# A change to a kernel

A Trainium2 kernel in raw Bass. Each change is traced through the code before it is run; then its result is given, and at the end why.

## The inputs

The reference program's inputs, by name, type and shape:

~~~text
x: float32 [6250, 256]
src: int32 [100000]
dst: int32 [100000]
edge_weight: float32 [100000]
L0_gnn_W_weight: float32 [256, 256]
L0_gnn_W_bias: float32 [256]
L0_ffn_W_ih: float32 [1024, 256]
L0_ffn_W_hh: float32 [1024, 256]
L0_ffn_b_ih: float32 [1024]
L0_ffn_b_hh: float32 [1024]
L0_ffn_W_lin: float32 [2, 256]
L0_ffn_b_lin: float32 [2]
L0_ffn_fw_att: float32 [1, 256]
L0_ffn_bw_att: float32 [1, 256]
~~~

## The kernel

This version passes the check below.

~~~python
from contextlib import ExitStack
import concourse.bass as bass
from concourse import mybir
N, D, E = 6250, 256, 100000
P = 128
G4 = 4 * D
EP, EC = 125, 800
NB = -(-N // P)
LASTB = N - (NB - 1) * P
TILES = (E + NB * (P - 1)) // P + 1
TU = 10
TILES = -(-TILES // TU) * TU
SEGS, SEGL = 125, 50
WARM = 74
SU = 16
CH = 160
NCH = EC // CH
XPR = WARM + N + WARM + SEGL
TOL = 2.0 ** -19
EPS = 1e-5
CLOSED = -1.0e4
def build(nc, A, out, slow_sweeps=SEGS - 1, tol=TOL):
    f32, i32, u8 = mybir.dt.float32, mybir.dt.int32, mybir.dt.uint8
    u32 = mybir.dt.uint32
    bf16 = mybir.dt.bfloat16
    ALU = mybir.AluOpType
    ACT = mybir.ActivationFunctionType
    AX = mybir.AxisListType
    ds = bass.ds
    RMAX = bass.bass_isa.ReduceOp.max
    sup_d = nc.dram_tensor("support_scratch", [NB * P, D], f32).ap()
    rec_d = nc.dram_tensor("record_scratch", [P * TILES, 3], f32).ap()
    xp_d = nc.dram_tensor("gate_input_scratch", [XPR, G4], f32).ap()
    x1_d = nc.dram_tensor("x1_scratch", [NB * P, D], f32).ap()
    with ExitStack() as ctx:
        def sb(name, shape, dt=f32):
            return ctx.enter_context(nc.sbuf_tensor(name, shape, dt))
        def pb(name, shape, dt=f32):
            return ctx.enter_context(nc.psum_tensor(name, shape, dt))
        def sem(name):
            return ctx.enter_context(nc.semaphore(name))
        big_a = sb("big_a", [P, NB + 1, D])
        big_b = sb("big_b", [P, NB + 1, D])
        big_c = sb("big_c", [P, NB + 1, D])
        consts = sb("consts_sb", [P, 5, P])
        ident, iota, before, shift, ones = (consts[:, i, :] for i in range(5))
        w_gnn = sb("w_gnn", [P, 2, D])
        b_gnn = sb("b_gnn", [P, D])
        w_ih = sb("w_ih", [P, 2, G4])
        b_ih = sb("b_ih_sb", [P, G4])
        b_hh = sb("b_hh_sb", [P, G4])
        w_lin = sb("w_lin", [P, 2, D])
        b_lin = sb("b_lin", [P, 2])
        fw = sb("fw", [P, D])
        bw = sb("bw", [P, D])
        records = sb("records", [P, TILES, 3])
        recs = records[:].rearrange("p t k -> p (t k)")[0:EP, 0:EC * 3].rearrange("p (c k) -> p c k", k=3)
        rec2 = records[:]
        posf = sb("posf", [EP, EC])
        cum = sb("cum", [EP, CH])
        cnt = sb("cnt", [EP, NB])
        pos0 = sb("pos0", [EP, NB])
        tot = sb("tot", [P, NB])
        tot_i = sb("tot_i", [P, NB], i32)
        tiles_f = sb("tiles_f", [P, NB])
        ends = sb("ends", [P, NB])
        ends_col = sb("ends_col", [NB, 1])
        table = sb("table", [1, TILES], i32)
        stg_i = sb("stg_i", [EP, 2, SU // 2], u32)
        stg_r = sb("stg_r", [EP, 2, SU // 2, 3])
        stg_g = sb("stg_g", [P, 2, TU // 2], u32)
        stg_w = sb("stg_w", [P, 2, TU // 2, 2])
        sums = sb("sums", [P, NB])
        var = sb("var", [P, NB])
        rstd = sb("rstd", [P, NB])
        tmp = sb("tmp", [P, NB])
        xn = sb("xn", [P, 2, D])
        xt = sb("xt", [P, 2, 2, P])
        pr = sb("pr", [P, 2, G4])
        gmax = sb("gmax", [P, 1])
        gall = sb("gall", [P, 1])
        flag = sb("flag", [1, 1], i32)
        spare = big_c[:].rearrange("p b f -> p (b f)")
        taken = {"rank": 0, "gather": 0, "lstm": 0}
        def part(stage, shape, dt=f32):
            size = 1
            for n in shape[1:]:
                size *= n
            at = taken[stage]
            taken[stage] += size
            view = spare[0:shape[0], at:at + size]
            if dt != f32:
                view = view.bitcast(dt)
            if len(shape) == 3:
                view = view.rearrange("p (a b) -> p a b", a=shape[1])
            return view
        src_sb = part("rank", [EP, EC], i32)
        dst_sb = part("rank", [EP, EC], i32)
        bk_i = part("rank", [EP, EC], i32)
        pos_i = part("rank", [EP, EC], i32)
        w_sb = part("rank", [EP, EC])
        bk = part("rank", [EP, EC])
        mask = part("rank", [EP, EC // 4]).bitcast(u8)
        bk_c = part("rank", [EP, CH])
        pos_c = part("rank", [EP, CH])
        mask_c = part("rank", [EP, CH // 4]).bitcast(u8)
        tile_iota = part("rank", [NB, TILES])
        tile_ge = part("rank", [NB, TILES])
        table_f = part("rank", [1, TILES])
        rows = part("gather", [P, TU, D])
        oneh = part("gather", [P, TU, P])
        w_hh = part("lstm", [P, 2, G4])
        xp = part("lstm", [SEGS, 2, G4])
        h_s = part("lstm", [SEGS, 2, D])
        c_s = part("lstm", [SEGS, 2, D])
        start = part("lstm", [SEGS, 2, D])
        gap = part("lstm", [P, 2, D])
        h_t = part("lstm", [P, 2, SEGS])
        act_g, act_i, act_f, act_o, act_c = (part("lstm", [SEGS, D]) for _ in range(5))
        late = records[:].rearrange("p t k -> p (t k)")
        run, diff, base, ig, fc = (late[0:SEGS, i * D:(i + 1) * D] for i in range(5))
        logit = late[0:SEGS, 5 * D:5 * D + 2 * SEGL].rearrange("p (a b) -> p a b", a=2)
        gate = late[0:SEGS, 6 * D:6 * D + SEGL]
        hs = big_a[0:SEGS, 0:SEGL, :]
        x1s = big_b[0:SEGS, 0:SEGL, :]
        wr = big_c[0:SEGS, 0:SEGL, :]
        bank = [pb(f"bank{i}", [P, 512]) for i in range(8)]
        load_w = sem("load_weights")
        load_r = sem("load_recurrent_weights")
        load_c = sem("load_constants")
        load_e = sem("load_edges")
        load_x = sem("load_x")
        zeroed = sem("zeroed")
        rec_zero = sem("records_zeroed")
        v = sem("vector_chain")
        counted = sem("edges_counted")
        prefixed = sem("counts_prefixed")
        ends_r = sem("bucket_ends_ready")
        ends_t = sem("ends_transposed")
        ge_done = sem("tile_compare_done")
        table_s = sem("tile_blocks_summed")
        table_r = sem("tile_table_ready")
        placed = sem("edges_placed")
        staged = sem("scatter_staged")
        scat = [sem(f"scattered{i}") for i in range(2)]
        go = sem("gpsimd_may_issue")
        dgo = sem("vector_may_loop")
        rec_l = sem("records_loaded")
        gst = sem("gather_staged")
        gat = [sem(f"gathered{i}") for i in range(TU)]
        oh_r = sem("onehot_ready")
        prod = sem("tile_product_done")
        added = sem("tile_added")
        var_r = sem("variance_ready")
        sq = sem("sqrt_done")
        cdone = sem("rows_centred")
        xn_r = sem("normalised_ready")
        xt_p = sem("transposed_in_psum")
        xt_r = sem("transposed_ready")
        pj = sem("projected")
        pr_r = sem("projection_copied")
        st0 = [sem(f"projection_stored{i}") for i in range(2)]
        xn_r2 = sem("normalised2_ready")
        xt_p2 = sem("transposed2_in_psum")
        xt_r2 = sem("transposed2_ready")
        pj2 = sem("projected2")
        pr_r2 = sem("projection2_copied")
        st2 = [sem(f"projection2_stored{i}") for i in range(2)]
        x1_r = sem("x1_ready")
        x1_st = sem("x1_stored")
        x1_ld = sem("x1_by_segment_loaded")
        pad_r = sem("pad_rows_ready")
        pad_s = sem("pad_rows_stored")
        xp_l = [sem(f"gate_input_loaded{i}") for i in range(2)]
        inj = sem("gate_input_in_psum")
        gi_r = sem("gates_gi_ready")
        f_r = sem("gate_f_ready")
        o_r = sem("gate_o_ready")
        a_gi = sem("act_gi_done")
        a_f = sem("act_f_done")
        a_o = sem("act_o_done")
        a_c = sem("tanh_c_done")
        s_m = sem("state_products_done")
        s_c = sem("c_ready")
        s_h = sem("h_ready")
        t_p = sem("h_transposed_in_psum")
        t_r = sem("h_transposed_ready")
        kept = sem("h_kept")
        shf = sem("state_shifted")
        gapd = sem("gap_measured")
        gapa = sem("gap_over_all")
        flg = sem("flag_ready")
        shs = sem("shift_copied")
        fin = sem("lstm_finished")
        segt = sem("segment_totals_ready")
        segp = sem("segment_prefix_done")
        res = sem("result_ready")
        out_s = sem("result_stored")
        block = ctx.enter_context(nc.Block())
        STEPS = WARM + SEGL
        TSLOW = STEPS + slow_sweeps * SEGL
        @block.sync
        def _(sp):
            sp.dma_start(src_sb, A["src"].rearrange("(p c) -> p c", p=EP)).then_inc(load_e, 16)
            sp.dma_start(dst_sb, A["dst"].rearrange("(p c) -> p c", p=EP)).then_inc(load_e, 16)
            sp.dma_start(w_sb, A["edge_weight"].rearrange("(p c) -> p c", p=EP)).then_inc(load_e, 16)
            sp.dma_start(consts[:], A["consts"].rearrange("k p f -> p k f")).then_inc(load_c, 16)
            sp.dma_start(tile_iota, A["tile_iota"].partition_broadcast(NB)).then_inc(load_c, 16)
            sp.wait_ge(zeroed, 1)
            sp.dma_start(big_a[:, 0:NB - 1, :], A["x"][0:(NB - 1) * P, :].rearrange("(b p) f -> p b f", p=P)
                         ).then_inc(load_x, 16)
            sp.dma_start(big_a[0:LASTB, NB - 1, :], A["x"][(NB - 1) * P:N, :]).then_inc(load_x, 16)
            sp.wait_ge(zeroed, 2)
            sp.dma_start(rec_d.rearrange("(p t) k -> p (t k)", p=P),
                         rec2.rearrange("p t k -> p (t k)")).then_inc(rec_zero, 16)
            for k, (name, tile) in enumerate([("w_gnn", w_gnn), ("w_ih", w_ih)]):
                sp.dma_start(tile[:], A[name].rearrange("(k p) f -> p k f", p=P)).then_inc(load_w, 16)
            sp.dma_start(b_gnn[:], A["b_gnn"].partition_broadcast(P)).then_inc(load_w, 16)
            sp.dma_start(b_ih[:], A["b_ih"].partition_broadcast(P)).then_inc(load_w, 16)
            sp.dma_start(b_hh[:], A["b_hh"].partition_broadcast(P)).then_inc(load_w, 16)
            for l in range(2):
                sp.dma_start(w_lin[:, l, :], A["w_lin"][l, :].partition_broadcast(P)).then_inc(load_w, 16)
            sp.dma_start(b_lin[:], A["b_lin"].partition_broadcast(P)).then_inc(load_w, 16)
            sp.dma_start(fw[:], A["fw"].partition_broadcast(P)).then_inc(load_w, 16)
            sp.dma_start(bw[:], A["bw"].partition_broadcast(P)).then_inc(load_w, 16)
            def store_support(t, q, nth):
                first = sp.snap(t * P) if not isinstance(t, int) else t * P
                sp.wait_ge(pr_r, t + 1)
                sp.dma_start(sup_d[ds(first, P), :], pr[:, q, 0:D]).then_inc(st0[q], 16)
            with sp.Fori(0, NB // 2) as it:
                store_support(it * 2, 0, it)
                store_support(it * 2 + 1, 1, it)
            store_support(NB - 1, 0, NB // 2)
            for q in range(2):
                sp.wait_ge(scat[q], 16 * EC // 2)
            sp.dma_start(rec2.rearrange("p t k -> p (t k)"),
                         rec_d.rearrange("(p t) k -> p (t k)", p=P)).then_inc(rec_l, 16)
            sp.wait_ge(pad_r, 1)
            sp.dma_start(xp_d[0:WARM, :], pr[0:WARM, 0, :]).then_inc(pad_s, 16)
            sp.wait_ge(x1_r, 1)
            sp.dma_start(x1_d.rearrange("(b p) f -> p b f", p=P), big_b[:, 0:NB, :]).then_inc(x1_st, 16)
            def store_gate_input(t, q):
                first = sp.snap(t * P + WARM) if not isinstance(t, int) else t * P + WARM
                sp.wait_ge(pr_r2, t + 1)
                sp.dma_start(xp_d[ds(first, P), :], pr[:, q, :]).then_inc(st2[q], 16)
            sp.wait_ge(pad_s, 16)
            with sp.Fori(0, NB // 2) as it:
                store_gate_input(it * 2, 0)
                store_gate_input(it * 2 + 1, 1)
            store_gate_input(NB - 1, 0)
            sp.wait_ge(pr_r2, NB)
            sp.dma_start(w_hh, A["w_hh"].rearrange("(k p) f -> p k f", p=P)).then_inc(load_r, 16)
            sp.wait_ge(st2[0], 16 * (NB // 2 + 1))
            sp.wait_ge(st2[1], 16 * (NB // 2))
            sp.wait_ge(x1_st, 16)
            sp.dma_start(x1s, x1_d[0:N, :].rearrange("(k l) f -> k l f", l=SEGL)).then_inc(x1_ld, 16)
            def load_gate_input(u, t, q, first=False):
                row = t if isinstance(t, int) else sp.snap(t)
                if not first:
                    sp.wait_ge(inj, u - 1)
                sp.dma_start(xp[:, q, :], xp_d[ds(row, SEGS, step=SEGL), :]).then_inc(xp_l[q], 16)
            load_gate_input(0, 0, 0, True)
            load_gate_input(1, 1, 1, True)
            with sp.Fori(1, STEPS // 2) as it:
                load_gate_input(it * 2, it * 2, 0)
                load_gate_input(it * 2 + 1, it * 2 + 1, 1)
            sp.wait_ge(flg, 1)
            ok = sp.value_load(flag[0:1, 0:1], min_val=0, max_val=1)
            with sp.If(ok == 0):
                with sp.Fori(0, slow_sweeps) as sweep:
                    with sp.Fori(0, SEGL // 2) as it:
                        for q in range(2):
                            load_gate_input(sweep * SEGL + it * 2 + (STEPS + q), it * 2 + (WARM + q), q)
            sp.wait_ge(res, 1)
            sp.dma_start(out.rearrange("(k l) f -> k l f", l=SEGL), wr).then_inc(out_s, 16)
            sp.wait_ge(out_s, 16)
        @block.gpsimd
        def _(pool):
            nc.gpsimd.memset(big_a[:, NB - 1, :], 0.0).then_inc(zeroed, 1)
            nc.gpsimd.memset(rec2, 0.0).then_inc(zeroed, 1)
            nc.gpsimd.memset(big_b[:], 0.0).then_inc(zeroed, 1)
            pool.wait_ge(rec_zero, 16)
            HU = SU // 2
            with pool.Fori(0, EC // SU) as it:
                for q in range(2):
                    pool.wait_ge(staged, it * 2 + (q + 1))
                    pool.sem_inc(go, 1)
                    for j in range(HU):
                        pool.indirect_dma_start(
                            out=rec_d, out_offset=bass.IndirectOffsetOnAxis(ap=stg_i[:, q, j:j + 1], axis=0),
                            in_=stg_r[:, q, j, :], in_offset=None).then_inc(scat[q], 16)
            GU = TU // 2
            for q in range(2):
                pool.wait_ge(st0[q], 16 * (NB // 2 + 1 - q))
            def gather(it):
                for q in range(2):
                    pool.wait_ge(gst, it * 2 + (q + 1))
                    pool.sem_inc(go, 1)
                    for j in range(GU):
                        s = q * GU + j
                        pool.indirect_dma_start(
                            out=rows[:, s, :], out_offset=None, in_=sup_d,
                            in_offset=bass.IndirectOffsetOnAxis(ap=stg_g[:, q, j:j + 1], axis=0)
                        ).then_inc(gat[s], 16)
            with pool.Fori(0, TILES // TU) as it:
                gather(it)
            pool.wait_ge(s_h, WARM)
            nc.gpsimd.tensor_copy(start[:, 0, :], h_s[:, 1, :])
            nc.gpsimd.tensor_copy(start[:, 1, :], c_s[:, 1, :]).then_inc(kept, 1)
            def keep(u, j, q):
                pool.wait_ge(s_h, u + 1)
                nc.gpsimd.tensor_copy(hs[:, ds(j, 1), :], h_s[:, q:q + 1, :]).then_inc(kept, 1)
            with pool.Fori(0, SEGL // 2) as it:
                for q in range(2):
                    keep(it * 2 + (WARM + q), it * 2 + q, q)
            pool.wait_ge(kept, SEGL + 1)
            pool.wait_ge(gapd, 1)
            nc.gpsimd.partition_all_reduce(gall[:], gmax[:], P, RMAX).then_inc(gapa, 1)
            pool.wait_ge(flg, 1)
            ok = pool.value_load(flag[0:1, 0:1], min_val=0, max_val=1)
            with pool.If(ok == 0):
                with pool.Fori(0, slow_sweeps) as sweep:
                    with pool.Fori(0, SEGL // 2) as it:
                        for q in range(2):
                            keep(sweep * SEGL + it * 2 + (STEPS + q), it * 2 + q, q)
                pool.wait_ge(kept, SEGL * (slow_sweeps + 1) + 1)
            pool.sem_inc(fin, 1)
        @block.scalar
        def _(act):
            HU = SU // 2
            GU = TU // 2
            def stage_scatter(it, q, first=False):
                if not first:
                    act.wait_ge(scat[q], it * (16 * HU))
                nc.scalar.copy(stg_i[:, q, :], posf[:, ds(it * SU + q * HU, HU)])
                nc.scalar.copy(stg_r[:, q, :, :], recs[:, ds(it * SU + q * HU, HU), :]).then_inc(staged, 1)
            def sqrt_var():
                act.wait_ge(var_r, 1)
                nc.scalar.activation(tmp[:], var[:], ACT.Sqrt).then_inc(sq, 1)
            def copy_transposed(t, q, ready, used, out_ready, first=False):
                act.wait_ge(ready, t + 1)
                if not first:
                    act.wait_ge(used, t - 1)
                nc.scalar.copy(xt[:, q, :, :], bank[q][:, 0:2 * P].rearrange("p (k n) -> p k n", k=2)
                               ).then_inc(out_ready, 1)
            act.wait_ge(placed, 1)
            stage_scatter(0, 0, True)
            stage_scatter(0, 1, True)
            sqrt_var()
            copy_transposed(0, 0, xt_p, pj, xt_r, True)
            stage_scatter(1, 0)
            copy_transposed(1, 1, xt_p, pj, xt_r, True)
            stage_scatter(1, 1)
            with act.Fori(2, NB // 2 + 1) as it:
                copy_transposed(it * 2 - 2, 0, xt_p, pj, xt_r)
                stage_scatter(it, 0)
                copy_transposed(it * 2 - 1, 1, xt_p, pj, xt_r)
                stage_scatter(it, 1)
            copy_transposed(NB - 1, 0, xt_p, pj, xt_r)
            with act.Fori(NB // 2 + 1, EC // SU) as it:
                stage_scatter(it, 0)
                stage_scatter(it, 1)
            def stage_gather(it, q, first=False):
                if not first:
                    act.wait_ge(prod, it * TU + (q * GU + GU - TU))
                src = rec2[:, ds(it * TU + q * GU, GU), :]
                nc.scalar.copy(stg_g[:, q, :], src[:, :, 0])
                nc.scalar.copy(stg_w[:, q, :, :], src[:, :, 1:3]).then_inc(gst, 1)
            act.wait_ge(rec_l, 16)
            stage_gather(0, 0, True)
            stage_gather(0, 1, True)
            with act.Fori(1, TILES // TU) as it:
                stage_gather(it, 0)
                stage_gather(it, 1)
            act.wait_ge(var_r, 2)
            nc.scalar.activation(tmp[:], var[:], ACT.Sqrt).then_inc(sq, 1)
            copy_transposed(0, 0, xt_p2, pj2, xt_r2, True)
            copy_transposed(1, 1, xt_p2, pj2, xt_r2, True)
            with act.Fori(1, NB // 2) as it:
                copy_transposed(it * 2, 0, xt_p2, pj2, xt_r2)
                copy_transposed(it * 2 + 1, 1, xt_p2, pj2, xt_r2)
            copy_transposed(NB - 1, 0, xt_p2, pj2, xt_r2)
            def step(u, q):
                act.wait_ge(gi_r, u + 1)
                nc.scalar.activation(act_g, bank[3 * q][0:SEGS, 0:D], ACT.Tanh)
                nc.scalar.activation(act_i, bank[3 * q][0:SEGS, D:2 * D], ACT.Sigmoid).then_inc(a_gi, 1)
                act.wait_ge(f_r, u + 1)
                nc.scalar.activation(act_f, bank[3 * q + 1][0:SEGS, 0:D], ACT.Sigmoid).then_inc(a_f, 1)
                act.wait_ge(o_r, u + 1)
                nc.scalar.activation(act_o, bank[3 * q + 2][0:SEGS, 0:D], ACT.Sigmoid).then_inc(a_o, 1)
                act.wait_ge(s_c, u + 1)
                nc.scalar.activation(act_c, c_s[:, q, :], ACT.Tanh).then_inc(a_c, 1)
            with act.Fori(0, STEPS // 2) as it:
                step(it * 2, 0)
                step(it * 2 + 1, 1)
            act.wait_ge(flg, 1)
            ok = act.value_load(flag[0:1, 0:1], min_val=0, max_val=1)
            with act.If(ok == 0):
                with act.Fori(0, slow_sweeps) as sweep:
                    with act.Fori(0, SEGL // 2) as it:
                        for q in range(2):
                            step(sweep * SEGL + it * 2 + (STEPS + q), q)
        @block.vector
        def _(dve):
            count = [0]
            def link(ins):
                count[0] += 1
                ins.then_inc(v, 1)
                dve.wait_ge(v, count[0])
            V = nc.vector
            dve.wait_ge(load_e, 48)
            V.tensor_scalar(bk_i, src_sb, 7, None, ALU.arith_shift_right)
            link(V.tensor_scalar(pos_i, src_sb, P - 1, None, ALU.bitwise_and))
            dve.wait_ge(rec_zero, 16)
            V.tensor_copy(recs[:, :, 2], pos_i)
            V.tensor_copy(recs[:, :, 1], w_sb)
            V.tensor_copy(recs[:, :, 0], dst_sb)
            link(V.tensor_copy(bk, bk_i))
            dve.wait_ge(load_c, 32)
            with dve.Fori(0, NB) as b:
                V.tensor_scalar(mask, bk, iota[0:EP, ds(b, 1)], None, ALU.is_equal).then_inc(v, 1)
                dve.wait_ge(v, b * 2 + (count[0] + 1))
                V.tensor_reduce(cnt[:, ds(b, 1)], mask, AX.X, ALU.add).then_inc(v, 1)
                dve.wait_ge(v, b * 2 + (count[0] + 2))
            count[0] += 2 * NB
            V.memset(pos_c, 0.0).then_inc(counted, 1)
            dve.wait_ge(prefixed, 1)
            link(V.tensor_copy(tot[:], bank[0][:, 0:NB]))
            link(V.tensor_scalar(tot_i[:], tot[:], float(P - 1), None, ALU.add))
            link(V.tensor_scalar(tot_i[:], tot_i[:], 7, None, ALU.arith_shift_right))
            link(V.tensor_copy(tiles_f[:], tot_i[:]))
            link(V.tensor_tensor_scan(ends[:], tiles_f[:], tiles_f[:], 0.0, ALU.add, ALU.bypass))
            link(V.tensor_tensor(tmp[:], ends[:], tiles_f[:], ALU.subtract))
            link(V.tensor_scalar(tmp[:], tmp[:], float(P), -1.0, ALU.mult, ALU.add))
            V.tensor_tensor(pos0[:], tmp[0:EP, :], bank[1][0:EP, 0:NB], ALU.add).then_inc(ends_r, 1)
            dve.wait_ge(ends_r, 1)
            each = 4 * NB + 2
            with dve.Fori(0, NCH) as c:
                V.tensor_scalar(bk_c, bk[:, ds(c * CH, CH)], 0.0, None, ALU.add).then_inc(v, 1)
                dve.wait_ge(v, c * each + (count[0] + 1))
                dve.sem_inc(dgo, 1)
                with dve.Fori(0, NB) as b:
                    n = c * each + b * 4 + (count[0] + 1)
                    V.tensor_scalar(mask_c, bk_c, iota[0:EP, ds(b, 1)], None, ALU.is_equal).then_inc(v, 1)
                    dve.wait_ge(v, n + 1)
                    V.tensor_tensor_scan(cum[:], mask_c, mask_c, pos0[:, ds(b, 1)], ALU.add, ALU.bypass).then_inc(v, 1)
                    dve.wait_ge(v, n + 2)
                    V.tensor_scalar(pos0[:, ds(b, 1)], cum[:, CH - 1:CH], 0.0, None, ALU.add).then_inc(v, 1)
                    V.copy_predicated(pos_c, mask_c, cum[:]).then_inc(v, 1)
                    dve.wait_ge(v, n + 4)
                V.tensor_scalar(posf[:, ds(c * CH, CH)], pos_c, 0.0, None, ALU.add).then_inc(v, 1)
                dve.wait_ge(v, c * each + (count[0] + each))
            count[0] += each * NCH
            link(V.tensor_copy(pos_i, posf[:]))
            V.tensor_scalar(bk_i, pos_i, 7, None, ALU.arith_shift_right)
            link(V.tensor_scalar(pos_i, pos_i, P - 1, None, ALU.bitwise_and))
            link(V.tensor_copy(bk, bk_i))
            V.scalar_tensor_tensor(posf[:], pos_i, float(TILES), bk, ALU.mult, ALU.add).then_inc(placed, 1)
            dve.wait_ge(ends_t, 1)
            link(V.tensor_copy(ends_col[:], bank[2][0:NB, 0:1]))
            V.tensor_scalar(tile_ge, tile_iota, ends_col[:, 0:1], None, ALU.is_ge).then_inc(ge_done, 1)
            dve.wait_ge(table_s, 1)
            V.tensor_scalar(table_f[0:1, 0:512], bank[3][0:1, 0:512], float(NB - 1), float(D), ALU.min, ALU.mult)
            link(V.tensor_scalar(table_f[0:1, 512:TILES], bank[4][0:1, 0:TILES - 512], float(NB - 1), float(D),
                                 ALU.min, ALU.mult))
            link(V.tensor_copy(table[:], table_f))
            def norm(rowsin, nth):
                link(V.tensor_reduce(sums[:], rowsin, AX.X, ALU.add))
                link(V.tensor_scalar(sums[:], sums[:], 1.0 / D, None, ALU.mult))
                link(V.tensor_tensor(big_c[:, 0:NB, :], rowsin,
                                     sums[:].rearrange("p (b o) -> p b o", o=1).broadcast_to([P, NB, D]), ALU.subtract))
                squares = pr[:].rearrange("p a (b f) -> p (a b) f", f=D)
                with dve.Fori(0, NB // 8) as b:
                    n = b * 2 + count[0]
                    part_c = big_c[:, ds(b * 8, 8), :]
                    V.tensor_tensor(squares, part_c, part_c, ALU.mult).then_inc(v, 1)
                    dve.wait_ge(v, n + 1)
                    V.tensor_reduce(sums[:, ds(b * 8, 8)], squares, AX.X, ALU.add).then_inc(v, 1)
                    dve.wait_ge(v, n + 2)
                count[0] += NB // 8 * 2
                link(V.tensor_tensor(squares[:, 0, :], big_c[:, NB - 1, :], big_c[:, NB - 1, :], ALU.mult))
                link(V.tensor_reduce(sums[:, NB - 1:NB], squares[:, 0, :], AX.X, ALU.add))
                V.tensor_scalar(var[:], sums[:], 1.0 / D, EPS, ALU.mult, ALU.add).then_inc(var_r, 1)
                dve.wait_ge(sq, nth)
                link(V.reciprocal(rstd[:], tmp[:]))
                link(V.tensor_tensor(tmp[:], rstd[:], rstd[:], ALU.mult))
                link(V.tensor_tensor(tmp[:], tmp[:], var[:], ALU.mult))
                link(V.tensor_scalar(tmp[:], tmp[:], -0.5, 1.5, ALU.mult, ALU.add))
                link(V.tensor_tensor(rstd[:], rstd[:], tmp[:], ALU.mult))
            def normalise(t, q, ready, free, first=False):
                if not first:
                    dve.wait_ge(free, t - 1)
                V.tensor_scalar(xn[:, q:q + 1, :], big_c[:, ds(t, 1), :], rstd[:, ds(t, 1)], None,
                                ALU.mult).then_inc(ready, 1)
            def evacuate_support(t, q, first=False):
                dve.wait_ge(pj, t + 1)
                if not first:
                    dve.wait_ge(st0[q], t * 8 - q * 8)
                V.tensor_tensor(pr[:, q, 0:D], bank[2 + q][:, 0:D], b_gnn[:], ALU.add).then_inc(pr_r, 1)
            dve.wait_ge(load_x, 32)
            dve.wait_ge(zeroed, 1)
            norm(big_a[:, 0:NB, :], 1)
            dve.wait_ge(load_w, 16 * 10)
            V.tensor_tensor(b_ih[:], b_ih[:], b_hh[:], ALU.add)
            normalise(0, 0, xn_r, xt_p, True)
            normalise(1, 1, xn_r, xt_p, True)
            evacuate_support(0, 0, True)
            normalise(2, 0, xn_r, xt_p)
            evacuate_support(1, 1, True)
            normalise(3, 1, xn_r, xt_p)
            with dve.Fori(1, NB // 2 - 1) as it:
                evacuate_support(it * 2, 0)
                normalise(it * 2 + 2, 0, xn_r, xt_p)
                evacuate_support(it * 2 + 1, 1)
                normalise(it * 2 + 3, 1, xn_r, xt_p)
            evacuate_support(NB - 3, 0)
            normalise(NB - 1, 0, xn_r, xt_p)
            evacuate_support(NB - 2, 1)
            evacuate_support(NB - 1, 0)
            dve.wait_ge(st0[0], 16 * (NB // 2 + 1))
            dve.wait_ge(st0[1], 16 * (NB // 2))
            link(V.memset(pr[:], 0.0))
            V.memset(pr[0:WARM, 0, D:2 * D], CLOSED)
            V.memset(pr[0:WARM, 0, 3 * D:4 * D], CLOSED).then_inc(pad_r, 1)
            GU = TU // 2
            regs = [dve.alloc_register(f"tile_block{s}") for s in range(TU)]
            acc = big_b[:].rearrange("p b f -> p (b f)")
            def onehots(it, q):
                dve.wait_ge(gst, it * 2 + q + 1)
                for j in range(GU):
                    s = q * GU + j
                    V.tensor_scalar(oneh[:, s, :], iota[:], stg_w[:, q, j, 1:2], stg_w[:, q, j, 0:1],
                                    ALU.is_equal, ALU.mult).then_inc(oh_r, 1)
            def add_tiles(it, q, vals):
                for j in range(GU):
                    s = q * GU + j
                    dve.wait_ge(prod, it * TU + (s + 1))
                    at = acc[:, ds(vals[s], D)]
                    V.tensor_tensor(at, at, bank[s % 2][:, 0:D], ALU.add).then_inc(added, 1)
                    dve.wait_ge(added, it * TU + (s + 1))
            dve.wait_ge(zeroed, 3)
            onehots(0, 0)
            def blocks(it):
                dve.reg_load(regs, table[0:1, ds(it * TU, TU)])
                return [dve.snap(r, min_val=0, max_val=(NB - 1) * D) for r in regs]
            with dve.Fori(0, TILES // TU - 1) as it:
                vals = blocks(it)
                onehots(it, 1)
                add_tiles(it, 0, vals)
                onehots(it + 1, 0)
                add_tiles(it, 1, vals)
            last = TILES // TU - 1
            vals = blocks(last)
            onehots(last, 1)
            add_tiles(last, 0, vals)
            add_tiles(last, 1, vals)
            dve.wait_ge(pad_s, 16)
            V.tensor_tensor(big_b[:, 0:NB, :], big_b[:, 0:NB, :], big_a[:, 0:NB, :], ALU.add).then_inc(x1_r, 1)
            dve.wait_ge(x1_r, 1)
            norm(big_b[:, 0:NB, :], 2)
            def evacuate_gates(t, q, first=False):
                dve.wait_ge(pj2, t + 1)
                if not first:
                    dve.wait_ge(st2[q], t * 8 - q * 8)
                for c in range(2):
                    last = V.tensor_tensor(pr[:, q, c * 512:c * 512 + 512], bank[2 + 2 * q + c][:],
                                           b_ih[:, c * 512:c * 512 + 512], ALU.add)
                last.then_inc(pr_r2, 1)
            dve.wait_ge(pad_s, 16)
            normalise(0, 0, xn_r2, xt_p2, True)
            normalise(1, 1, xn_r2, xt_p2, True)
            evacuate_gates(0, 0, True)
            normalise(2, 0, xn_r2, xt_p2)
            evacuate_gates(1, 1, True)
            normalise(3, 1, xn_r2, xt_p2)
            with dve.Fori(1, NB // 2 - 1) as it:
                evacuate_gates(it * 2, 0)
                normalise(it * 2 + 2, 0, xn_r2, xt_p2)
                evacuate_gates(it * 2 + 1, 1)
                normalise(it * 2 + 3, 1, xn_r2, xt_p2)
            evacuate_gates(NB - 3, 0)
            normalise(NB - 1, 0, xn_r2, xt_p2)
            evacuate_gates(NB - 2, 1)
            evacuate_gates(NB - 1, 0)
            V.memset(gap, 0.0)
            V.memset(c_s, 0.0).then_inc(s_m, 1)
            V.memset(h_t, 0.0).then_inc(t_r, 1)
            dve.wait_ge(s_m, 1)
            def step(u, q, extra, own=None):
                dve.wait_ge(a_gi, u + 1)
                V.tensor_tensor(ig, act_g, act_i, ALU.mult).then_inc(s_m, 1)
                dve.wait_ge(a_f, u + 1)
                V.tensor_tensor(fc, act_f, c_s[:, 1 - q, :], ALU.mult).then_inc(s_m, 1)
                if own is not None:
                    dve.wait_ge(kept, own)
                dve.wait_ge(s_m, u * 2 + 3)
                V.tensor_tensor(c_s[:, q, :], ig, fc, ALU.add).then_inc(s_c, 1)
                dve.wait_ge(a_c, u + 1)
                V.tensor_tensor(h_s[:, q, :], act_o, act_c, ALU.mult).then_inc(s_h, 1)
                copy_h(u + extra)
            def copy_h(n):
                dve.wait_ge(t_p, n + 1)
                V.tensor_copy(h_t, bank[6][:, 0:2 * P].rearrange("p (k n) -> p k n", k=2)[:, :, 0:SEGS]
                              ).then_inc(t_r, 1)
            with dve.Fori(0, WARM // 2) as it:
                step(it * 2, 0, 0)
                step(it * 2 + 1, 1, 0)
            with dve.Fori(0, SEGL // 2) as it:
                for q in range(2):
                    step(it * 2 + (WARM + q), q, 0, it * 2 + 1)
            dve.wait_ge(shf, 1)
            dve.wait_ge(kept, 1)
            for k in range(2):
                ins = V.tensor_tensor(gap[0:SEGS, k, :], bank[7][0:SEGS, k * D:(k + 1) * D], start[:, k, :],
                                      ALU.subtract)
            link(ins)
            V.tensor_reduce(gmax[:], gap, AX.XY, ALU.max, apply_absolute_value=True).then_inc(gapd, 1)
            dve.wait_ge(gapa, 1)
            V.tensor_scalar(flag[:], gall[0:1, :], tol, None, ALU.is_le).then_inc(flg, 1)
            dve.wait_ge(flg, 1)
            ok = dve.value_load(flag[0:1, 0:1], min_val=0, max_val=1)
            with dve.If(ok == 0):
                with dve.Fori(0, slow_sweeps) as sweep:
                    dve.wait_ge(shf, sweep + 1)
                    dve.wait_ge(kept, sweep * SEGL + (SEGL + 1))
                    V.tensor_copy(h_s[:, 1, :], bank[7][0:SEGS, 0:D])
                    V.tensor_copy(c_s[:, 1, :], bank[7][0:SEGS, D:2 * D]).then_inc(shs, 1)
                    dve.wait_ge(shs, sweep + 1)
                    copy_h(sweep * (SEGL + 1) + STEPS)
                    dve.sem_inc(dgo, 1)
                    with dve.Fori(0, SEGL // 2) as it:
                        for q in range(2):
                            step(sweep * SEGL + it * 2 + (STEPS + q), q, sweep + 1,
                                 sweep * SEGL + it * 2 + (SEGL + q))
            dve.wait_ge(fin, 1)
            for l in range(2):
                link(V.tensor_tensor(wr, hs, w_lin[0:SEGS, l:l + 1, :].broadcast_to([SEGS, SEGL, D]), ALU.mult))
                link(V.tensor_reduce(logit[:, l, :], wr, AX.X, ALU.add))
            link(V.tensor_scalar(logit[:, 0, :], logit[:, 0, :], b_lin[0:SEGS, 0:1], None, ALU.add))
            link(V.scalar_tensor_tensor(gate, logit[:, 1, :], b_lin[0:SEGS, 1:2], logit[:, 0, :],
                                        ALU.add, ALU.is_gt))
            link(V.tensor_tensor(wr, hs, gate.rearrange("k (l o) -> k l o", o=1).broadcast_to([SEGS, SEGL, D]),
                                 ALU.mult))
            V.tensor_reduce(run, wr.rearrange("k l f -> k f l"), AX.X, ALU.add).then_inc(segt, 1)
            V.tensor_tensor(diff, fw[0:SEGS, :], bw[0:SEGS, :], ALU.subtract)
            dve.wait_ge(segp, 1)
            link(V.tensor_tensor(base, bank[6][0:SEGS, D:2 * D], bw[0:SEGS, :], ALU.mult))
            link(V.tensor_tensor(run, bank[6][0:SEGS, 0:D], diff, ALU.mult))
            link(V.tensor_tensor(run, run, base, ALU.add))
            dve.wait_ge(x1_ld, 16)
            with dve.Fori(0, SEGL) as j:
                n = j * 4 + count[0]
                V.tensor_tensor(ig, wr[:, ds(j, 1), :].rearrange("k l f -> k (l f)"), diff, ALU.mult).then_inc(v, 1)
                V.scalar_tensor_tensor(fc, hs[:, ds(j, 1), :].rearrange("k l f -> k (l f)"), 2.0,
                                       x1s[:, ds(j, 1), :].rearrange("k l f -> k (l f)"), ALU.mult, ALU.add)
                V.tensor_tensor(base, wr[:, ds(j, 1), :].rearrange("k l f -> k (l f)"), fw[0:SEGS, :], ALU.mult
                                ).then_inc(v, 1)
                dve.wait_ge(v, n + 2)
                V.tensor_tensor(run, run, ig, ALU.add)
                V.tensor_tensor(fc, fc, base, ALU.subtract).then_inc(v, 1)
                dve.wait_ge(v, n + 3)
                V.tensor_tensor(wr[:, ds(j, 1), :].rearrange("k l f -> k (l f)"), fc, run, ALU.add).then_inc(v, 1)
                dve.wait_ge(v, n + 4)
            count[0] += 4 * SEGL
            V.memset(run[0:1, 0:1], 0.0).then_inc(res, 1)
        @block.tensor
        def _(pe):
            mm = nc.tensor.matmul
            pe.wait_ge(load_c, 32)
            pe.wait_ge(counted, 1)
            mm(bank[1][0:EP, 0:NB], before[0:EP, 0:EP], cnt[:], start=True, stop=True)
            mm(bank[0][:, 0:NB], ones[0:EP, :], cnt[:], start=True, stop=True).then_inc(prefixed, 1)
            pe.wait_ge(ends_r, 1)
            mm(bank[2][0:NB, 0:1], ends[0:1, :], ones[0:1, 0:1], start=True, stop=True).then_inc(ends_t, 1)
            pe.wait_ge(ge_done, 1)
            mm(bank[3][0:1, 0:512], ones[0:NB, 0:1], tile_ge[:, 0:512], start=True, stop=True)
            mm(bank[4][0:1, 0:TILES - 512], ones[0:NB, 0:1], tile_ge[:, 512:TILES], start=True, stop=True
               ).then_inc(table_s, 1)
            def transpose_rows(t, q, ready, copied, done, first=False):
                pe.wait_ge(ready, t + 1)
                if not first:
                    pe.wait_ge(copied, t - 1)
                for k in range(2):
                    ins = nc.tensor.transpose(bank[q][:, k * P:(k + 1) * P], xn[:, q, k * P:(k + 1) * P], ident[:])
                ins.then_inc(done, 1)
            def project_support(t, q, first=False):
                pe.wait_ge(xt_r, t + 1)
                if not first:
                    pe.wait_ge(pr_r, t - 1)
                for k in range(2):
                    ins = mm(bank[2 + q][:, 0:D], xt[:, q, k, :], w_gnn[:, k, :], start=k == 0, stop=k == 1)
                ins.then_inc(pj, 1)
            def project_gates(t, q, first=False):
                pe.wait_ge(xt_r2, t + 1)
                if not first:
                    pe.wait_ge(pr_r2, t - 1)
                for c in range(2):
                    for k in range(2):
                        ins = mm(bank[2 + 2 * q + c][:], xt[:, q, k, :], w_ih[:, k, c * 512:(c + 1) * 512],
                                 start=k == 0, stop=k == 1)
                ins.then_inc(pj2, 1)
            def all_blocks(project, ready, copied, done):
                transpose_rows(0, 0, ready, copied, done, True)
                transpose_rows(1, 1, ready, copied, done, True)
                project(0, 0, True)
                transpose_rows(2, 0, ready, copied, done)
                project(1, 1, True)
                transpose_rows(3, 1, ready, copied, done)
                with pe.Fori(1, NB // 2 - 1) as it:
                    project(it * 2, 0)
                    transpose_rows(it * 2 + 2, 0, ready, copied, done)
                    project(it * 2 + 1, 1)
                    transpose_rows(it * 2 + 3, 1, ready, copied, done)
                project(NB - 3, 0)
                transpose_rows(NB - 1, 0, ready, copied, done)
                project(NB - 2, 1)
                project(NB - 1, 0)
            pe.wait_ge(load_w, 16 * 10)
            all_blocks(project_support, xn_r, xt_r, xt_p)
            def tile_products(it, first=False):
                for s in range(TU):
                    pe.wait_ge(oh_r, it * TU + (s + 1))
                    pe.wait_ge(gat[s], it * 16 + 16)
                    if not (first and s < 2):
                        pe.wait_ge(added, it * TU + (s - 1))
                    mm(bank[s % 2][:, 0:D], oneh[:, s, :], rows[:, s, :], start=True, stop=True).then_inc(prod, 1)
            tile_products(0, True)
            with pe.Fori(1, TILES // TU) as it:
                tile_products(it)
            all_blocks(project_gates, xn_r2, xt_r2, xt_p2)
            PARTS = ((0, 0, 2 * D, gi_r), (1, 2 * D, D, f_r), (2, 3 * D, D, o_r))
            def inject(u, nth, q, first=False):
                pe.wait_ge(xp_l[q], nth * 16 + 16)
                if not first:
                    pe.wait_ge(a_o, u - 1)
                for c, at, width, _ in PARTS:
                    ins = mm(bank[3 * q + c][0:SEGS, 0:width], ident[0:SEGS, 0:SEGS], xp[:, q, at:at + width],
                             start=True, stop=False)
                ins.then_inc(inj, 1)
            def recur(u, q, extra):
                pe.wait_ge(t_r, u + extra + 1)
                for c, at, width, ready in PARTS:
                    for k in range(2):
                        ins = mm(bank[3 * q + c][0:SEGS, 0:width], h_t[:, k, :], w_hh[:, k, at:at + width],
                                 start=False, stop=k == 1)
                    ins.then_inc(ready, 1)
            def transpose_h(q):
                for k in range(2):
                    ins = nc.tensor.transpose(bank[6][:, k * P:k * P + SEGS], h_s[:, q, k * P:(k + 1) * P],
                                              ident[0:SEGS, 0:SEGS])
                ins.then_inc(t_p, 1)
            def shift_state():
                for k, state in enumerate((h_s, c_s)):
                    ins = mm(bank[7][0:SEGS, k * D:(k + 1) * D], shift[0:SEGS, 0:SEGS], state[:, 1, :],
                             start=True, stop=True)
                ins.then_inc(shf, 1)
            def pair(u, nth, extra, last=False):
                for q in range(2):
                    recur(u + q, q, extra)
                    if not (last and q):
                        inject(u + (q + 1), nth + q, 1 - q)
                    pe.wait_ge(s_h, u + (q + 1))
                    transpose_h(q)
            pe.wait_ge(pr_r2, NB)
            pe.wait_ge(load_r, 16)
            inject(0, 0, 0, True)
            recur(0, 0, 0)
            inject(1, 0, 1, True)
            pe.wait_ge(s_h, 1)
            transpose_h(0)
            recur(1, 1, 0)
            inject(2, 1, 0)
            pe.wait_ge(s_h, 2)
            transpose_h(1)
            with pe.Fori(1, STEPS // 2 - 1) as it:
                pair(it * 2, it, 0)
            pair(STEPS - 2, STEPS // 2 - 1, 0, True)
            shift_state()
            pe.wait_ge(flg, 1)
            ok = pe.value_load(flag[0:1, 0:1], min_val=0, max_val=1)
            with pe.If(ok == 0):
                with pe.Fori(0, slow_sweeps) as sweep:
                    pe.wait_ge(shs, sweep + 1)
                    transpose_h(1)
                    first = sweep * SEGL + STEPS
                    nth = sweep * (SEGL // 2) + STEPS // 2
                    inject(first, nth, 0)
                    with pe.Fori(0, SEGL // 2 - 1) as it:
                        pair(sweep * SEGL + it * 2 + STEPS, sweep * (SEGL // 2) + it + STEPS // 2, sweep + 1)
                    pair(sweep * SEGL + (STEPS + SEGL - 2), sweep * (SEGL // 2) + (STEPS // 2 + SEGL // 2 - 1),
                         sweep + 1, True)
                    shift_state()
            pe.wait_ge(segt, 1)
            mm(bank[6][0:SEGS, 0:D], before[0:SEGS, 0:SEGS], run, start=True, stop=True)
            mm(bank[6][0:SEGS, D:2 * D], ones[0:SEGS, 0:SEGS], run, start=True, stop=True).then_inc(segp, 1)
def kernel(**inputs):
    import numpy as np
    import concourse.bacc as bacc
    from concourse.bass_utils import run_bass_kernel_spmd as run
    def gates_first(a):
        return np.concatenate([a[2 * D:3 * D], a[0:D], a[D:2 * D], a[3 * D:4 * D]], axis=0)
    a = {k: np.asarray(val) for k, val in inputs.items()}
    consts = np.zeros((5, P, P), np.float32)
    consts[0] = np.eye(P)
    consts[1] = np.arange(P)[None, :]
    consts[2] = np.triu(np.ones((P, P)), 1)
    consts[3] = np.eye(P, k=1)
    consts[4] = 1.0
    arrays = {
        "x": a["x"], "src": a["src"], "dst": a["dst"], "edge_weight": a["edge_weight"],
        "w_gnn": a["L0_gnn_W_weight"].T, "b_gnn": a["L0_gnn_W_bias"],
        "w_ih": gates_first(a["L0_ffn_W_ih"]).T, "w_hh": gates_first(a["L0_ffn_W_hh"]).T,
        "b_ih": gates_first(a["L0_ffn_b_ih"]), "b_hh": gates_first(a["L0_ffn_b_hh"]),
        "w_lin": a["L0_ffn_W_lin"], "b_lin": a["L0_ffn_b_lin"],
        "fw": a["L0_ffn_fw_att"].reshape(D), "bw": a["L0_ffn_bw_att"].reshape(D),
        "consts": consts, "tile_iota": np.arange(TILES, dtype=np.float32),
    }
    arrays = {f"in_{k}": np.ascontiguousarray(val) for k, val in arrays.items()}
    nc = bacc.Bacc("TRN2", target_bir_lowering=False, num_devices=1)
    aps = {k[3:]: nc.dram_tensor(k, val.shape, mybir.dt.from_np(val.dtype), kind="ExternalInput").ap()
           for k, val in arrays.items()}
    out = nc.dram_tensor("out", (N, D), mybir.dt.float32, kind="ExternalOutput").ap()
    build(nc, aps, out)
    r = run(nc, [arrays], core_ids=[0])
    return r.results[0]["out"]
~~~

## The check

Each version is built for the chip and then run in the instruction-level simulator with its race detector on. The run must end, and the outputs must be finite and agree with the reference within bounds. A version can fail by a data race, a semaphore race, a deadlock, NaN or inf, wrong values, a read of memory that it has not written, or a refusal by the build. The simulator fills memory that was never written with NaN and refuses most reads of bytes that still belong to an earlier tile.

## Change 1, to the kernel above

~~~diff
--- before.py
+++ after.py
@@ -19,7 +19,7 @@
 TOL = 2.0 ** -19
 EPS = 1e-5
 CLOSED = -1.0e4
-def build(nc, A, out, slow_sweeps=SEGS - 1, tol=TOL):
+def build(nc, A, out, slow_sweeps=2, tol=-1.0):
     f32, i32, u8 = mybir.dt.float32, mybir.dt.int32, mybir.dt.uint8
     u32 = mybir.dt.uint32
     bf16 = mybir.dt.bfloat16
@@ -632,6 +632,8 @@
                         for q in range(2):
                             step(sweep * SEGL + it * 2 + (STEPS + q), q, sweep + 1,
                                  sweep * SEGL + it * 2 + (SEGL + q))
+                dve.wait_ge(shf, slow_sweeps + 1)
+                dve.sem_inc(dgo, 1)
             dve.wait_ge(fin, 1)
             for l in range(2):
                 link(V.tensor_tensor(wr, hs, w_lin[0:SEGS, l:l + 1, :].broadcast_to([SEGS, SEGL, D]), ALU.mult))
~~~

### Trace

1. The diff:
   - Hunk 1 changes the defaults of `build`: `slow_sweeps` goes from 124 to 2 and `tol` from 2^-19 to -1.0. This touches `flag`, every `If(ok == 0)` and the loop bounds inside them.
   - Hunk 2 adds, at the end of the vector `If`, a wait for `shf` at 3 and a `sem_inc(dgo, 1)`.

2. Which branch runs? `gmax` uses `apply_absolute_value=True`, so `gall` is at least 0. `is_le` against -1.0 gives 0, and `flag` is 0. All five engines wait for `flg` at 1 before loading it, so all enter the repair branch. `kernel` passes neither argument, so the defaults hold.

3. Can `shf` reach 3? `shift_state()` runs once after the main steps, then once per sweep: 1, 2, 3. The vector waits inside sweeps 0 and 1 are for 1 and 2, and the new one is for 3. PE's last shift needs only `s_h` for the last step, already issued by vector, so no cycle forms. Only PE increments `shf`. No engine waits on `dgo`.

4. Transpose counts, with STEPS = 124. Main leaves `t_p` = 124 and `t_r` = 125. In sweep 0, `wait_ge(shs, 1)` then `transpose_h(1)` gives `t_p` = 125, and `copy_h(124)` waits for 125, giving `t_r` = 126. `recur(124, 0, 1)` waits for 126. The step at u = 173 has `copy_h(174)` waiting for 175 = 124 + 51. Sweep 1 opens with `copy_h(175)` waiting for 176, which its extra transpose supplies. These agree.

5. Gate input counts. Main injects 0..123, so `inj` = 124. SP at u = 124 waits for 123, which covers the last read of `xp[:, 0]` at u = 122. `inject(124, 62, 0)` waits for `xp_l[0]` at 1008 = 63 loads: 62 main plus one. In sweep 1, `nth` = 87 waits for 1408 = 88 loads, and 62 + 25 + 1 = 88. The last pair omits its second inject, so each sweep injects 50. Loaded rows restart at `WARM + q` and end at 123, correct for tokens 0..49 of each segment.

6. Can `h_s` be overwritten before `keep` reads it? After main `kept` = 51. Sweep 0 waits for 51 before replacing slot 1. Step j waits for 50 + j: j = 2 needs 52, meaning keep 0 is done; j = 49 needs 99, meaning keep 47 is done. Sweep 1 opens at 101. GpSimd's last wait is 50 * 3 + 1 = 151 = 51 + 100, so `fin` follows every write of `hs`.

7. Does the state copy collide with readers? `h_s[:, 1]` and `c_s[:, 1]` were read by PE's shift, covered by `shf`. The last transpose is covered by `t_p` in `copy_h`, and the tanh read by `a_c`. `transpose_h(1)` rewrites bank 6 after `shs`, issued after the previous `copy_h` on vector; the Trainium skill's PSUM page calls that engine's queue strict FIFO, and its VectorE page says the next op waits for the pipe to empty when held. FIFO alone is not a completion fence. Here the intervening copies carry further work, `c_s` waits for `shf`, and PE's sweep transpose follows the increment of the second later copy, so the bank 6 read is over.

8. Arithmetic of `s_m`: 1 + 2 per step; u = 124 waits for 251 = 1 + 250. Last u = 223 waits for 449 = 1 + 448. `s_c`, `s_h`, `a_gi` all use u + 1 over contiguous u = 0..223. `inject` at 124 waits for `a_o` 123, so bank 0..2 have been read.

9. The exit is the sensitive place. `wr` is `big_c[0:SEGS, 0:SEGL, :]` and `h_s`, `c_s` are parts of the same `big_c`. PE's third shift still reads them after `fin` may be met, because `fin` depends on `kept` alone. The added wait for `shf` at 3 makes those reads finish before `wr` is written. `w_hh` and `xp` readers precede this shift on PE; the final loads into `xp` were consumed by injects. Bank 7 is not read again.

10. Values: the shift matrix moves segment k to k + 1 and gives segment 0 zero state, which its closed pad also gives. Two further sweeps refine starts that warm-up already brought close; nothing worsens them. The first repair sweep uses end states of the main pass.

11. Forecast: counts close and no value damage appears. The riskiest access is the write of `wr` over `h_s`/`c_s`, closed by `dve.wait_ge(shf, slow_sweeps + 1)`. The version should pass; the residual doubt is the newly executed branch.

Verdict before the run: it passes the check (chance of passing: 88 in 100).

### Result

The version failed with a data race.

~~~text
RaceCondition: Single-core race (core 0)
WRITE(big_c) without proper synchronization with prior op WRITE(big_c) which is DVE instruction #4202, but this WRITE is only synchronized with DVE instructions through #4201.
Prior Instruction I-1575 : DVE TensorCopy wait:S[h_transposed_in_psum]>=R[DVE_tmp_1572] out=[dt.float32@big_c_set+6144:[[12800, 128], [1, 250]]] in=[dt.float32@bank6_set:[[512, 128], [128, 2], [1, 125]]]  update:S[h_transposed_ready]++1
Current Instruction I-1585 : DVE TensorTensor wait:S[lstm_finished]>=1 out=[dt.float32@big_c_set:[[12800, 125], [1, 12800]]] in=[dt.float32@big_a_set:[[12800, 125], [1, 12800]], dt.float32@w_lin_set:[[512, 125], [0, 50], [1, 256]]] op=AluOpType.mult  update:S[vector_chain]++1
~~~

## Trying a fix

The message sets I-1585, the first write of `wr` over `big_c`, against I-1575, a `copy_h` write of `h_t`, which starts at offset 6144 of `big_c`. Both run on DVE. I-1585 is ordered only through #4201; the copy is #4202. On the skipped branch, `link(ins)` in the gap measurement waits for a DVE operation later than the last main `copy_h`. `tol=-1.0` forces the repair branch, whose last `copy_h(225)` has no DVE wait after it: `shf` comes from PE, `fin` follows `kept`, and neither depends on that copy. A repair must wait for its `t_r`: 1 memset, 124 main copies and 2 * 51 sweep copies make 227. The branch end, beside the `shf` wait, keeps the count off the skipped path.

~~~diff
--- before.py
+++ after.py
@@ -634,4 +634,5 @@
                                  sweep * SEGL + it * 2 + (SEGL + q))
                 dve.wait_ge(shf, slow_sweeps + 1)
+                dve.wait_ge(t_r, slow_sweeps * (SEGL + 1) + (STEPS + 1))
                 dve.sem_inc(dgo, 1)
             dve.wait_ge(fin, 1)
~~~

The wait reaches 227 only when the last `h_t` copy finishes, so `wr` is ordered after #4202 and the DVE work before it. That copy needs only `t_p` at 226, which PE supplies before its final shift, so no cycle forms. A count too high would deadlock, but both sweeps add 51. Other `big_c` users are covered by `shf`, `kept` and `a_c`. A later fault hidden by this stop is the remaining doubt. Chance of passing: 91 in 100.

The patched version passed the check.

The pass confirms that the `t_r` wait at 227 is reached and closes the reported pair; the patched version was not run on a chip. It cures the fault. "has no DVE wait after it" is false as worded: DVE still waits for `shf` and `fin`, but neither covers that copy. It gives up only the overlap of that copy with what follows. "A repair must wait for its `t_r`" is too strict: a wait for the increment of a later DVE operation, such as `link(ins)` gives on the skipped path, would cover the copy too.

## Why change 1 failed

By the message's rule, DVE's own earlier write must be covered, by a wait or an explicit drain, before DVE overwrites those bytes. `fin` rests on `s_h`, which is raised before the copy. Before the change the repair branch had the same gap, but if the fast path ran, which is likely, waits on `v`, `gapa` and `flg` covered the last main copy. Chip harm is unclear: the Trainium skill's VectorE page denies that DRAIN makes a same-engine read after write safe; this is write after write.

The trace in hindsight. Step 9 went wrong. It looked at the right place, the write of `wr` over old parts of `big_c`, but weighed readers, such as "PE's third shift still reads them", and no writer except the loads into `xp`. It considered `h_s`, `c_s`, `w_hh` and `xp`, left out `h_t`, and never asked who last wrote it. Step 4 counted `t_r` up to 126 and did not carry it to its final value, which no engine awaited before the patched version: the last `recur` needs only 226.

Step 7 noted that "FIFO alone is not a completion fence", yet the trace did not apply this to the last `copy_h` before `wr`. Step 11 named `dve.wait_ge(shf, slow_sweeps + 1)` as closing the write; it closes PE's reads, not DVE's earlier write of `h_t`, so its forecast of a pass was wrong. The `shf`, `inj`, `xp_l`, `kept` and `s_m` counts in steps 3, 5, 6 and 8 hold.

To carry over. Where a buffer is reused under an overlapping view, take every path that leads to the reuse, list the last writer as well as the last reader of every part in it, and find the wait that covers each write, including writes by the same engine, and each read.
